# A change to a kernel

A Trainium2 kernel in raw Bass. Each change is traced through the code before it is run; then its result is given, and at the end why.

## The inputs

From the reference program:

~~~python
kernel_name = 'mk_gnn_resnorm_d1_gnn_r32_7b1ed2'
~~~

The reference program's inputs, by name, type and shape:

~~~text
x: float32 [50000, 160]
src: int32 [50000]
dst: int32 [50000]
edge_attr_16: float32 [50000, 16]
edge_attr_4: float32 [50000, 4]
node_vec1: float32 [50000, 1]
L0_gnn_Wfc1: float32 [16, 64]
L0_gnn_Wfc2: float32 [64, 192]
L0_gnn_Wsc0: float32 [64, 64]
L0_gnn_Wsc1: float32 [32, 32]
L0_gnn_Wl1_0: float32 [64, 64]
L0_gnn_Wl1_1: float32 [32, 32]
L0_gnn_Wl2_s: float32 [96, 64]
L0_gnn_Wl2_v: float32 [96, 32]
L0_gnn_Wa: float32 [96, 1]
~~~

## The kernel

This version passes the check below. Parts that the changes do not touch are left out, as marked.

~~~python
from contextlib import ExitStack
import concourse.bass as bass
from concourse import mybir
P = 128
F32 = mybir.dt.float32
I32 = mybir.dt.int32
ALU = mybir.AluOpType
ACT = mybir.ActivationFunctionType
AX_X = mybir.AxisListType.X
MUL0, MUL1 = 64, 32
VEC = 3 * MUL1
D = MUL0 + VEC
FC_IN, FC_H = 16, 64
HID = MUL0 + MUL1
BLOCK = 8
PAIRS = BLOCK // 2
GROUP = 4
RING = 4
REST = 6
EPS = 1e-5
XW = 1 + D
QX = XW
GW = XW + MUL1
GATE, CNT, LABEL = 0, 1 + D, 2 + D
SW = 2 + D
AW = 3 + D
WP = 64
WC_ROWS = 3
WINDOW = WC_ROWS * WP
Y_C = 1 + D
YW = Y_C + 1 + MUL0
W_H = 0
W_W = W_H + PAIRS * P
W_E0 = W_W + 4 * P
W_E1 = W_E0 + P
W_Y0 = W_E1 + P
W_YB = W_Y0 + 2 * (1 + MUL0)
W_Y1 = W_YB + 2 * MUL1
W_SA = W_Y1 + VEC + 1 + MUL0
W_SB = W_SA + P
WC = W_SB + P
LAST = D - P
def gnn_kernel(nc, table, x_g, src_t, dst_t, dst_rows, sh_t, ea_t, weights, out):
    NP = table.shape[0]
    T = src_t.shape[1]
    NB = T // BLOCK
    NQ = T // 2
    NG = NP // (P * GROUP)
    NT = NP // P
    EP = T * P
    BASE = EP + WINDOW
    ROWS = NP + P
    FILL = max(f for f in range(1, 9) if ROWS // P % f == 0)
    CH = 4
# ... lines 55 to 58 left out
    rows = nc.dram_tensor("rows", [BASE + ROWS, AW], F32, kind="Internal").ap()
    starts_dram = nc.dram_tensor("starts_dram", [CH * P], F32, kind="Internal").ap()
    with ExitStack() as ctx:
        def sb(name, shape, dt=F32):
            return ctx.enter_context(nc.sbuf_tensor(name, shape, dt))
        def sem(name):
            return ctx.enter_context(nc.semaphore(name))
        ps = ctx.enter_context(nc.psum_tensor("ps", [P, 8, 512], F32))
        wt = sb("wt", [P, WC])
# ... lines 68 to 74 left out
        dsts_i = sb("dsts_i", [P, T], I32)
        dsts = sb("dsts", [P, T])
        shs = sb("shs", [P, T, 4])
        eas = sb("eas", [P, NB, P])
        zeros = sb("zeros", [P, FILL, AW])
        pads = sb("pads", [WP, WC_ROWS, AW])
        heads_i = sb("heads_i", [1, T], I32)
        heads = sb("heads", [1, T])
        bound = sb("bound", [P, CH])
        seq = sb("seq", [P, 2, T], I32)
        greater = sb("greater", [P, T])
        wrong = sb("wrong", [P, 1])
        below = sb("below", [P, CH, T])
        tiles_below = sb("tiles_below", [P, CH])
        at_tile = sb("at_tile", [P, CH])
        at_tile_i = sb("at_tile_i", [P, CH], I32)
# ... lines 91 to 118 left out
        h_sb = sb("h_sb", [P, 2, P])
# ... lines 120 to 141 left out
        rstd = sb("rstd", [P, RING, GROUP])
        shift = sb("shift", [P, RING, GROUP])
        t_ps = ps[:, 0, 0:3 * P].rearrange("p (c e) -> p c e", e=P)
        h_ps = ps[:, 1, 0:P]
        e_ps = ps[:, 2, 0:3 * P].rearrange("p (c e) -> p c e", e=P)
        w_ps = ps[:, 3, :].rearrange("p (c e) -> p c e", e=P)
        y_ps = ps[:, 4, 0:2 * YW].rearrange("p (s w) -> p s w", s=2)
        yb_ps = ps[:, 5, 0:2 * MUL1].rearrange("p (s w) -> p s w", s=2)
        heads_ps = ps[:, 6, 0:T]
        wrong_ps = ps[0:1, 7, 0:1]
        g_ps = ps[:, 7, 0:SW]
        xt_ps = ps[:, 0:2, :].rearrange("p c (k e) -> p (c k) e", e=P)
        agg_ps = [ps[:, n:n + 2, :].rearrange("p c (k e) -> p (c k) e", k=2) for n in (2, 6)]
# ... lines 155 to 157 left out
        tables_in = sem("tables_in")
        rest_in = sem("rest_in")
        weights_in = sem("weights_in")
        order_in = sem("order_in")
        consts_set = sem("consts_set")
        consts_ready = sem("consts_ready")
        iotas_set = sem("iotas_set")
# ... lines 165 to 173 left out
        heads_ready = sem("heads_ready")
        heads_spread = sem("heads_spread")
        below_ready = sem("below_ready")
# ... lines 177 to 187 left out
        wrong_summed = sem("wrong_summed")
# ... lines 189 to 202 left out
        h_ready = sem("h_ready")
        h_out = sem("h_out")
        e_ready = sem("e_ready")
        e_out = sem("e_out")
        w_ready = sem("w_ready")
# ... lines 208 to 250 left out
        block = ctx.enter_context(nc.Block())
        def edge_steps(engine, step, between={}):
            for i in range(2):
                for j in range(PAIRS):
                    step(i, j)
                    if (i, j) in between:
                        between[i, j]()
            with engine.Fori(2, NB) as i:
                for j in range(PAIRS):
                    step(i, j)
            if NB in between:
                between[NB]()
            for j in range(3):
                step(NB, j)
        def alive(i, j, behind):
            return not isinstance(i, int) or 0 <= PAIRS * i + j - behind < NQ
        def has(i, j, behind):
            return not isinstance(i, int) or PAIRS * i + j - behind >= 0
        def done(i, j, behind=0):
            return PAIRS * i + (j - behind + 1)
        def node_steps(engine, step):
            for g in range(2 * RING):
                step(g // RING, g % RING)
            with engine.Fori(2, NG // RING) as i:
                for b in range(RING):
                    step(i, b)
            for g in range(NG // RING * RING, NG + 8):
                step(g // RING, g % RING)
        def group_alive(i, b, behind):
            return not isinstance(i, int) or 0 <= RING * i + b - behind < NG
        def group_has(i, b, behind):
            return not isinstance(i, int) or RING * i + b - behind >= 0
        def groups(i, b, behind=0):
            return RING * i + (b - behind + 1)
        def side(h):
            return slice(h * WP, (h + 1) * WP)
        def block_rows(ap, first):
            return ap[bass.ds(first * P, P), :]
        @block.sync
        def _(sp):
            first = slice(0, 2 * BLOCK * 4), slice(0, 2 * P)
            rest = slice(2 * BLOCK * 4, T * 4)
            sh_all = shs[:].rearrange("p t m -> p (t m)")
            ea_all = eas[:].rearrange("p b e -> p (b e)")
            sp.dma_start(srcs[:], src_t).then_inc(srcs_in, 16)
            sp.dma_start(wt[:], weights).then_inc(weights_in, 16)
            sp.dma_start(ea_all[:, first[1]], ea_t[:, first[1]]).then_inc(weights_in, 16)
            sp.dma_start(sh_all[:, first[0]], sh_t[:, first[0]]).then_inc(tables_in, 16)
            sp.dma_start(dsts_i[:], dst_t).then_inc(tables_in, 16)
            with nc.allow_non_contiguous_dma("one number of each tile of edges, once"):
                sp.dma_start(heads_i[:].unsqueeze(2),
                             dst_rows[0:EP].rearrange("(o t p) -> o t p", o=1, p=P)[:, :, 0:1]
                             ).then_inc(order_in, 16)
            for n in range(2):
                sp.dma_start(seq[:, n, :], dst_rows[n:n + EP].rearrange("(p k) -> p k", p=P)
                             ).then_inc(order_in, 16)
            sp.wait_ge(gathered[BLOCK - 1], 16)
            sp.dma_start(sh_all[:, rest], sh_t[:, rest]).then_inc(rest_in, 16)
            for n in range(REST):
                part = slice((2 + (NB - 2) * n // REST) * P, (2 + (NB - 2) * (n + 1) // REST) * P)
                sp.dma_start(ea_all[:, part], ea_t[:, part]).then_inc(rest_in, 16)
            sp.wait_ge(pads_ready, 1)
            sp.dma_start(rows[EP:BASE, :].rearrange("(p c) w -> p (c w)", c=WC_ROWS),
                         pads[:].rearrange("p c w -> p (c w)")).then_inc(pads_out, 16)
            def store_messages(i):
                for half in range(2):
                    sp.wait_ge(msg_ready, PAIRS * i + (2 * half + 2))
                    sp.dma_start(
                        rows[bass.ds(i * (BLOCK * P) + half * (4 * P), 4 * P), :].rearrange(
                            "(p n) w -> p (n w)", n=4),
                        msg[:, 4 * half:4 * half + 4, :].rearrange("p n w -> p (n w)")
                    ).then_inc(messages_out[half], 16)
            store_messages(0)
            sp.wait_ge(starts_ready, 1)
            with nc.allow_non_contiguous_dma("one number of each tile of nodes, once"):
                sp.dma_start(starts_dram.rearrange("(c p o) -> p c o", p=P, o=1),
# ... lines 327 to 330 left out
            for b in range(RING):
                sp.dma_start(xin[:, b].rearrange("p k w -> p (k w)"), block_rows(x_g, b)
                             ).then_inc(x_in[b], 16)
            with sp.Fori(1, NB) as i:
                store_messages(i)
            sp.wait_ge(prepared, 1)
            is_general = sp.value_load(general_i[0:1, 0:1], min_val=0, max_val=1)
            for half in range(2):
                sp.wait_ge(messages_out[half], 16 * NB)
            sp.wait_ge(pads_out, 16)
            with sp.If(is_general != 0):
# ... lines 342 to 351 left out
                def load_tile(t):
                    sp.dma_start(g_msg[:], rows[bass.ds(t * P, P), :]).then_inc(g_loaded, 16)
                    sp.dma_start(g_dst[:], dst_rows[bass.ds(t * P, P)].partition_broadcast(P)
                                 ).then_inc(g_loaded, 16)
# ... lines 356 to 359 left out
                sp.wait_ge(g_added, 16 * T)
            def step(i, b):
                if group_alive(i, b, 0):
                    _, firsts = nc.values_load_multi_w_load_instructions(
                        start_i[0:1, bass.ds((RING * i + b) * GROUP, GROUP)],
                        engines=[mybir.EngineType.SP], min_val=0, max_val=BASE + NP - P,
                        skip_runtime_bounds_check_because="a start is a count of edges, or the first "
                        "of a tile's own rows")
                    if group_has(i, b, RING):
                        sp.wait_ge(agg_done, groups(i, b, RING))
                    for k, first in enumerate(firsts):
                        sp.dma_start(win[side(k // 2), b, k % 2].rearrange("p c w -> p (c w)"),
                                     rows[bass.ds(first, WINDOW), :].rearrange(
                                         "(p c) w -> p (c w)", c=WC_ROWS)
                                     ).then_inc(win_in[b], 16)
                    if group_has(i, b, RING):
                        sp.wait_ge(pre_ready, groups(i, b, RING))
                        sp.wait_ge(ra_ready, groups(i, b, RING))
                        sp.dma_start(xin[:, b].rearrange("p k w -> p (k w)"),
                                     block_rows(x_g, RING * i + b)).then_inc(x_in[b], 16)
                if b % 2 == 1 and group_alive(i, b, 8):
                    sp.wait_ge(fin_ready, groups(i, b, 8))
                    sp.dma_start(block_rows(out, i * (RING // 2) + (b - 9) // 2),
                                 fin[:, b - 1:b + 1].rearrange("p g k w -> p (g k w)")
                                 ).then_inc(stored[b // 2], 16)
# ... lines 385 to 388 left out
        def _(pool):
# ... lines 390 to 421 left out
            def step(i, j):
                if not alive(i, j, 0):
                    return
                if j % 2 == 0:
                    for n in range(4):
                        if has(i, j, PAIRS):
                            pool.wait_ge(gathered[2 * j + n], 16 * i)
                    nc.gpsimd.tensor_copy(src_now[:, 2 * j:2 * j + 4],
                                          srcs[:, bass.ds(i * BLOCK + 2 * j, 4)]
                                          ).then_inc(src_ready, 1)
                    pool.wait_ge(src_ready, 2 * i + (j // 2 + 1))
                if has(i, j, PAIRS):
                    pool.wait_ge(t_ready, done(i, j, PAIRS))
                pool.sem_inc(gather_go, 1)
                for n in (2 * j, 2 * j + 1):
                    pool.indirect_dma_start(
                        out=gat[:, n, 0:XW], out_offset=None, in_=table,
                        in_offset=bass.IndirectOffsetOnAxis(ap=src_now[:, n:n + 1], axis=0)
                    ).then_inc(gathered[n], 16)
            def find_windows():
                pool.wait_ge(at_tile_i_ready, 1)
                for c in range(CH):
                    pool.indirect_dma_start(
                        out=picked[:, c, :], out_offset=None,
                        in_=dst_rows.rearrange("(t p) -> t p", p=P),
                        in_offset=bass.IndirectOffsetOnAxis(ap=at_tile_i[:, c:c + 1], axis=0)
                    ).then_inc(picked_in, 16)
            edge_steps(pool, step, {(0, 1): more_constants, (1, 3): find_windows})
            pool.wait_ge(prepared, 1)
            with pool.If(pool.value_load(general_i[0:1, 0:1], min_val=0, max_val=1) != 0):
                with pool.Fori(0, T) as t:
# ... lines 453 to 455 left out
                    pool.indirect_dma_start(
                        out=rows, out_offset=bass.IndirectOffsetOnAxis(ap=g_row[:, 0:1], axis=0),
                        in_=g_sum[:], in_offset=None, compute_op=ALU.add).then_inc(g_added, 16)
            def step(i, b):
                b0, b3 = b % 2, (b - 3) % 2
                if group_alive(i, b, 0):
                    pool.wait_ge(x_in[b], 16 * (i + 1))
                    if group_has(i, b, 2):
                        pool.wait_ge(xt_ready, groups(i, b, 2))
                    nc.gpsimd.tensor_tensor(
                        xa[:, b0, GROUP, :].rearrange("p (k w) -> p k w", k=GROUP),
                        xin[:, b, :, 1 + P:XW],
                        xin[:, b, :, 0:1].broadcast_to([P, GROUP, LAST]), ALU.mult)
                    nc.gpsimd.tensor_tensor(
                        xa[:, b0, 0:GROUP, :], xin[:, b, :, 1:1 + P],
                        xin[:, b, :, 0:1].broadcast_to([P, GROUP, P]), ALU.mult
                    ).then_inc(xa_ready, 1)
                    pool.wait_ge(win_in[b], 16 * GROUP * (i + 1))
                    if group_has(i, b, 2):
                        pool.wait_ge(hot_ready, groups(i, b, 2))
                    nc.gpsimd.tensor_tensor(
                        lab[:, b0], win[:, b, :, :, LABEL],
                        tile_base[:, bass.ds((RING * i + b) * 2, 2)].unsqueeze(2)
                        .broadcast_to([P, 2, WC_ROWS]), ALU.subtract).then_inc(lab_ready, 1)
                if group_alive(i, b, 3):
                    slot = (b - 3) % RING
                    pool.wait_ge(agg_ready, groups(i, b, 3))
                    pool.wait_ge(pre_ready, groups(i, b, 3))
                    if group_has(i, b, 3 + RING):
                        pool.wait_ge(fin_ready, groups(i, b, 3 + RING))
                    nc.gpsimd.tensor_tensor(res[:, slot], agg[:, b3], pre[:, b3], ALU.add
                                            ).then_inc(res_ready, 1)
            node_steps(pool, step)
        @block.tensor
        def _(pe):
            pe.wait_ge(weights_in, 32)
            pe.wait_ge(consts_ready, 4)
            pe.wait_ge(wy_ready, 6)
            def step(i, j):
                b0, b1, b2 = j % 2, (j - 1) % 2, (j - 2) % 2
                if alive(i, j, 0):
                    if has(i, j, 1):
                        pe.wait_ge(t_out, done(i, j, 1))
                    pe.wait_ge(q_ready, done(i, j))
                    nc.tensor.transpose(t_ps[:, 0, :],
                                        x0[:, b0].rearrange("p s w -> p (s w)"), ident[:])
                    for s in range(2):
                        last = nc.tensor.transpose(t_ps[:, 1 + s, :],
                                                   gat[:, 2 * j + s, 1 + MUL0:GW], ident[:])
                    last.then_inc(t_ready, 1)
                    if has(i, j, 1):
                        pe.wait_ge(h_out, done(i, j, 1))
                    nc.tensor.matmul(h_ps, wt[:, W_H + j * P:W_H + (j + 1) * P],
                                     eas[:, i, :] if isinstance(i, int)
                                     else eas[:, bass.ds(i, 1), :].squeeze(1),
                                     start=True, stop=True).then_inc(h_ready, 1)
                if alive(i, j, 1):
                    pe.wait_ge(t_out, done(i, j, 1))
                    if has(i, j, 2):
                        pe.wait_ge(e_out, done(i, j, 2))
                    nc.tensor.matmul(e_ps[:, 0, :], wt[:, W_E0:W_E0 + P], t_sb[:, b1, 0, :],
                                     start=True, stop=True)
                    nc.tensor.matmul(e_ps[:, 1:3, :].rearrange("p s e -> p (s e)"),
                                     wt[:, W_E1:W_E1 + P],
                                     t_sb[:, b1, 1:3, :].rearrange("p s e -> p (s e)"),
                                     start=True, stop=True).then_inc(e_ready, 1)
                    pe.wait_ge(h_out, done(i, j, 1))
                    if has(i, j, 2):
                        pe.wait_ge(mid_ready, done(i, j, 2))
                    for c in range(4):
                        w = W_W + c * P
                        last = nc.tensor.matmul(w_ps[:, c, :], wt[:, w:w + P], h_sb[:, b1, :],
                                                start=True, stop=True)
                    last.then_inc(w_ready, 1)
                if alive(i, j, 2):
                    pe.wait_ge(mid_ready, done(i, j, 2))
                    if has(i, j, 3):
                        pe.wait_ge(msg_ready, done(i, j, 3))
                    nc.tensor.matmul(y_ps[:, :, 0:1 + MUL0], mid[:, b2, 0, :],
                                     wy[:, 0:W_YB - W_Y0], start=True, stop=True)
                    nc.tensor.matmul(yb_ps.rearrange("p s w -> p (s w)"), mid[:, b2, 1, :],
                                     wy[:, W_YB - W_Y0:W_Y1 - W_Y0], start=True, stop=True)
                    for s in range(2):
                        last = nc.tensor.matmul(y_ps[:, s, 1 + MUL0:YW], mid[:, b2, 2 + s, :],
                                                wy[:, W_Y1 - W_Y0:W_SA - W_Y0],
                                                start=True, stop=True)
                    last.then_inc(y_ready, 1)
            def spread_heads():
                pe.wait_ge(heads_ready, 1)
                nc.tensor.matmul(heads_ps, ones[0:1, :], heads[:], start=True,
                                 stop=True).then_inc(heads_spread, 1)
                pe.wait_ge(wrong_ready, 1)
                nc.tensor.matmul(wrong_ps, wrong[:], ones[:, 0:1], start=True,
                                 stop=True).then_inc(wrong_summed, 1)
            def wait_rest():
                pe.wait_ge(rest_in, 16 + 16 * REST)
            edge_steps(pe, step, {(0, 2): spread_heads, (1, 3): wait_rest})
            pe.wait_ge(prepared, 1)
            with pe.If(pe.value_load(general_i[0:1, 0:1], min_val=0, max_val=1) != 0):
                with pe.Fori(0, T) as t:
                    pe.wait_ge(g_same_ready, t + 1)
                    nc.tensor.matmul(g_ps, g_same[:], g_msg[:, 0:SW], start=True,
                                     stop=True).then_inc(g_summed, 1)
            def step(i, b):
                if group_alive(i, b, 0):
                    if group_has(i, b, 1):
                        pe.wait_ge(xt_out, groups(i, b, 1))
                    pe.wait_ge(xa_ready, groups(i, b))
                    for k in range(GROUP + 1):
                        last = nc.tensor.transpose(xt_ps[:, k, :], xa[:, b % 2, k, :], ident[:])
                    last.then_inc(xt_ready, 1)
                if group_alive(i, b, 1):
                    b1 = (b - 1) % 2
                    pe.wait_ge(hot_ready, groups(i, b, 1))
                    if group_has(i, b, 3):
                        pe.wait_ge(agg_ready, groups(i, b, 3))
                    for k in range(2):
                        for c in range(WC_ROWS):
                            for h in range(2):
                                last = nc.tensor.matmul(
                                    agg_ps[b1][:, 2 * h + k, 0:SW], hot[side(h), b1, k, c, :],
                                    win[side(h), (b - 1) % RING, k, c, 0:SW],
                                    start=c == 0, stop=c == WC_ROWS - 1)
                    last.then_inc(agg_done, 1)
                    pe.wait_ge(xt_out, groups(i, b, 1))
                    if group_has(i, b, 2):
                        pe.wait_ge(pre_ready, groups(i, b, 2))
                    for k in range(GROUP):
                        nc.tensor.matmul(sca_ps[:, k, :], xt[:, b1, k, :],
                                         wy[:, W_SA - W_Y0:W_SB - W_Y0], start=True, stop=True)
                    last = nc.tensor.matmul(scb_ps.rearrange("p k w -> p (k w)"),
                                            xt[:, b1, GROUP, :],
                                            wy[:, W_SB - W_Y0:WC - W_Y0], start=True, stop=True)
                    last.then_inc(sc_ready, 1)
            pe.wait_ge(msg_ready, NQ)
            node_steps(pe, step)
        @block.scalar
        def _(act):
            act.wait_ge(consts_ready, 4)
            nc.scalar.activation(std[:, 0, 0:1], eps[:], ACT.Silu).then_inc(table_ready, 1)
            def step(i, j):
                b0, b1, b2 = j % 2, (j - 1) % 2, (j - 2) % 2
                if alive(i, j, 0):
                    act.wait_ge(t_ready, done(i, j))
                    if has(i, j, 2):
                        act.wait_ge(e_ready, done(i, j, 2))
                    nc.scalar.activation(t_sb[:, b0].rearrange("p c e -> p (c e)"),
                                         t_ps.rearrange("p c e -> p (c e)"),
                                         ACT.Copy).then_inc(t_out, 1)
                    act.wait_ge(h_ready, done(i, j))
                    if has(i, j, 2):
                        act.wait_ge(w_ready, done(i, j, 2))
                    nc.scalar.activation(h_sb[:, b0, :], h_ps, ACT.Silu,
                                         scale=FC_IN ** -0.5).then_inc(h_out, 1)
                if alive(i, j, 1):
                    act.wait_ge(e_ready, done(i, j, 1))
                    if has(i, j, 3):
                        act.wait_ge(mid_ready, done(i, j, 3))
                    nc.scalar.activation(e_sb[:, b1].rearrange("p c e -> p (c e)"),
                                         e_ps.rearrange("p c e -> p (c e)"),
                                         ACT.Copy).then_inc(e_out, 1)
                if alive(i, j, 2):
                    act.wait_ge(y_ready, done(i, j, 2))
                    if has(i, j, 4):
                        act.wait_ge(msg_ready, done(i, j, 4))
                    nc.scalar.activation(z[:, b2, :, 0:1 + MUL0], y_ps[:, :, Y_C:YW],
                                         ACT.Copy).then_inc(zc_ready, 1)
            edge_steps(act, step)
            def step(i, b):
                b0, b1 = b % 2, (b - 1) % 2
                if group_alive(i, b, 5):
                    past = (b - 5) % RING
                    act.wait_ge(stats_ready, groups(i, b, 5))
                    if group_has(i, b, 5 + RING):
                        act.wait_ge(rstd_ready, groups(i, b, 5 + RING))
                    else:
                        act.wait_ge(table_ready, 1)
                    nc.scalar.activation(std[:, past], stats[:, past, :, 2], ACT.Sqrt,
                                         scale=1.0 / D, bias=eps[:, 0:1]).then_inc(std_ready, 1)
                if group_alive(i, b, 0):
                    act.wait_ge(xt_ready, groups(i, b))
                    if group_has(i, b, 2):
                        act.wait_ge(sc_ready, groups(i, b, 2))
                    nc.scalar.activation(xt[:, b0, 0:GROUP].rearrange("p k e -> p (k e)"),
                                         ps[:, 0, :], ACT.Copy)
                    nc.scalar.activation(xt[:, b0, GROUP], xt_ps[:, GROUP, :], ACT.Copy
                                         ).then_inc(xt_out, 1)
                if group_alive(i, b, 2):
                    act.wait_ge(coef_ready, groups(i, b, 2))
                    if group_has(i, b, 4):
                        act.wait_ge(res_ready, groups(i, b, 4))
                    for k in range(GROUP):
                        last = nc.scalar.activation(agg[:, b0, k, :], agg_ps[b0][:, k, 1:1 + D],
                                                    ACT.Copy, scale=coef[:, b0, k:k + 1])
                    last.then_inc(agg_ready, 1)
                if group_alive(i, b, 5):
                    act.wait_ge(shift_ready, groups(i, b, 5))
                    if past % 2 == 0 and group_has(i, b, 5 + RING):
                        act.wait_ge(stored[past // 2], 16 * (i + (b - 5 - past) // RING))
                    for k in range(GROUP):
                        last = nc.scalar.activation(fin[:, past, k, :], res[:, past, k, :],
                                                    ACT.Identity, bias=shift[:, past, k:k + 1],
                                                    scale=rstd[:, past, k:k + 1])
                    last.then_inc(fin_ready, 1)
            node_steps(act, step)
        @block.vector
        def _(dve):
            dve.wait_ge(weights_in, 32)
            nc.vector.tensor_scalar(wy[:, 0:W_Y1 - W_Y0], wt[:, W_Y0:W_Y1], inv_fc * inv8 * inv96,
                                    None, ALU.mult).then_inc(wy_ready, 1)
            nc.vector.tensor_scalar(wy[0:VEC, W_Y1 - W_Y0:W_SA - W_Y0], wt[0:VEC, W_Y1:W_SA],
# ... lines 667 to 674 left out
            nc.vector.tensor_scalar(wy[:, W_SB - W_Y0:WC - W_Y0], wt[:, W_SB:WC], inv32,
                                    None, ALU.mult).then_inc(wy_ready, 1)
            dve.wait_ge(tables_in, 32)
            nc.vector.tensor_copy(dsts[:], dsts_i[:]).then_inc(dsts_ready, 1)
            dve.wait_ge(consts_ready, 4)
            dve.wait_ge(dsts_ready, 1)
            def at(i, j):
                return bass.ds(i * BLOCK + 2 * j, 2)
            def step(i, j):
                b0, b1 = j % 2, (j - 1) % 2
                i3 = i if j == 3 else i - 1
                j3 = (j - 3) % PAIRS
                n = 2 * j
                if alive(i, j, 0):
                    if has(i, j, PAIRS):
                        dve.wait_ge(msg_ready, done(i, j, PAIRS))
                    for s in range(2):
                        dve.wait_ge(gathered[n + s], 16 * (i + 1))
# ... lines 693 to 712 left out
                if alive(i, j, 2):
                    dve.wait_ge(w_ready, done(i, j, 2))
                    dve.wait_ge(e_out, done(i, j, 2))
                    if has(i, j, 4):
                        dve.wait_ge(y_ready, done(i, j, 4))
# ... lines 718 to 737 left out
                if alive(i, j, 3):
                    dve.wait_ge(zb_ready, done(i, j, 3))
                    dve.wait_ge(zc_ready, done(i, j, 3))
                    for s in range(2):
                        last = nc.vector.scalar_tensor_tensor(
                            out=msg[:, 2 * j3 + s, 0:1 + D], in0=y_ps[:, s, 0:Y_C],
                            scalar=sha[:, j3, s, 0:1], in1=z[:, b1, s, :],
                            op0=ALU.mult, op1=ALU.add)
                    last.then_inc(msg_ready, 1)
            def prepare_order():
                dve.wait_ge(order_in, 48)
                nc.vector.tensor_copy(heads[:], heads_i[:]).then_inc(heads_ready, 1)
                nc.vector.tensor_tensor(greater[:], seq[:, 0, :], seq[:, 1, :],
                                        ALU.is_gt).then_inc(greater_ready, 1)
                dve.wait_ge(iotas_set, 7)
                for ap in (column, tile_base, bound, node_base, g_label, g_spare):
                    nc.vector.tensor_copy(ap[:], ap[:].bitcast(I32)).then_inc(iotas_ready, 1)
                dve.wait_ge(greater_ready, 1)
                nc.vector.tensor_reduce(wrong[:], greater[:], AX_X, ALU.add
                                        ).then_inc(wrong_ready, 1)
            def prepare_tiles():
                dve.wait_ge(heads_spread, 1)
                dve.wait_ge(iotas_ready, 6)
                for c in range(CH):
                    last = nc.vector.tensor_scalar(below[:, c, :], heads_ps, bound[:, c:c + 1],
                                                   None, ALU.is_lt)
                last.then_inc(below_ready, 1)
                dve.wait_ge(below_ready, 1)
                nc.vector.tensor_reduce(tiles_below[:], below[:], AX_X, ALU.add
                                        ).then_inc(tiles_below_ready, 1)
                dve.wait_ge(tiles_below_ready, 1)
                nc.vector.tensor_scalar(at_tile[:], tiles_below[:], -1.0, 0.0, ALU.add, ALU.max
                                        ).then_inc(at_tile_ready, 1)
                dve.wait_ge(at_tile_ready, 1)
                nc.vector.tensor_copy(at_tile_i[:], at_tile[:]).then_inc(at_tile_i_ready, 1)
            def clear():
                nc.vector.memset(zeros[:], 0.0).then_inc(zeros_set, 1)
                nc.vector.memset(g_sum[:], 0.0).then_inc(zeros_set, 1)
            def prepare_starts():
                dve.wait_ge(rest_in, 16 + 16 * REST)
                dve.wait_ge(picked_in, 16 * CH)
                nc.vector.tensor_tensor(picked_below[:], picked[:],
                                        bound[:].unsqueeze(2).broadcast_to([P, CH, P]),
                                        ALU.is_lt).then_inc(picked_below_ready, 1)
                dve.wait_ge(picked_below_ready, 1)
                nc.vector.tensor_reduce(in_tile[:], picked_below[:], AX_X, ALU.add
                                        ).then_inc(in_tile_ready, 1)
                dve.wait_ge(in_tile_ready, 1)
                nc.vector.scalar_tensor_tensor(out=starts[:], in0=at_tile[:], scalar=float(P),
                                               in1=in_tile[:], op0=ALU.mult, op1=ALU.add
                                               ).then_inc(starts_ready, 1)
            def prepare_flag():
# ... lines 790 to 793 left out
                nc.vector.tensor_reduce(widest[:], widths[:], AX_X, ALU.max
                                        ).then_inc(widest_ready, 1)
                dve.wait_ge(widest_ready, 1)
                dve.wait_ge(wrong_summed, 1)
                nc.vector.scalar_tensor_tensor(out=general[:], in0=widest[:],
                                               scalar=float(WINDOW), in1=wrong_ps,
                                               op0=ALU.is_gt, op1=ALU.add
                                               ).then_inc(over_ready, 1)
                dve.wait_ge(over_ready, 1)
# ... lines 803 to 841 left out
            def take_stats(b, c):
                return nc.vector.bn_stats(
                    stats[:, b, 2 * c:2 * c + 2, :].rearrange("p k n -> p (k n)"),
                    res[:, b, 2 * c:2 * c + 2, :].rearrange("p k w -> p w k"))
            def step(i, b):
                b0, past = b % 2, (b - 5) % RING
                if group_alive(i, b, 2):
                    slot = (b - 2) % RING
                    g = groups(i, b, 2)
                    dve.wait_ge(agg_done, g)
                    nc.vector.tensor_scalar(cnt[:, b0], agg_ps[b0][:, :, CNT], 1.0, None,
                                            ALU.max).then_inc(cnt_ready, 1)
                    dve.wait_ge(sc_ready, g)
                    if group_has(i, b, 4):
                        dve.wait_ge(res_ready, groups(i, b, 4))
                    for sc, n, w in ((sca_ps, 0, P), (scb_ps, P, LAST)):
                        last = nc.vector.tensor_tensor(
                            pre[:, b0, :, n:n + w], sc, xin[:, slot, :, 1 + n:1 + n + w], ALU.add)
                    last.then_inc(pre_ready, 1)
                    dve.wait_ge(cnt_ready, g)
                    nc.vector.reciprocal(rcnt[:, b0], cnt[:, b0]).then_inc(rcnt_ready, 1)
                if group_alive(i, b, 4):
                    dve.wait_ge(res_ready, groups(i, b, 4))
                    if group_has(i, b, 4 + RING):
                        dve.wait_ge(shift_ready, groups(i, b, 4 + RING))
                    take_stats(b, 0)
                if group_alive(i, b, 2):
                    dve.wait_ge(rcnt_ready, g)
                    nc.vector.tensor_tensor(ra[:, b0], rcnt[:, b0], xin[:, slot, :, 0],
                                            ALU.mult).then_inc(ra_ready, 1)
                if group_alive(i, b, 4):
                    take_stats(b, 1).then_inc(stats_ready, 1)
                if group_alive(i, b, 2):
                    dve.wait_ge(ra_ready, g)
                    nc.vector.tensor_tensor(rr[:, b0], ra[:, b0], ra[:, b0],
                                            ALU.mult).then_inc(rr_ready, 1)
                if group_alive(i, b, 5):
                    dve.wait_ge(std_ready, groups(i, b, 5))
                    if group_has(i, b, 5 + RING):
                        dve.wait_ge(fin_ready, groups(i, b, 5 + RING))
                    nc.vector.reciprocal(rstd[:, past], std[:, past]).then_inc(rstd_ready, 1)
                if group_alive(i, b, 2):
                    dve.wait_ge(rr_ready, g)
                    nc.vector.tensor_tensor(coef[:, b0], rr[:, b0], agg_ps[b0][:, :, GATE],
                                            ALU.mult).then_inc(coef_ready, 1)
                if group_alive(i, b, 0):
                    dve.wait_ge(lab_ready, groups(i, b))
                    if group_has(i, b, 2):
                        dve.wait_ge(agg_done, groups(i, b, 2))
                    nc.vector.tensor_tensor(
                        hot[:, b0].rearrange("p k c e -> p (k c) e"),
                        column[:].unsqueeze(1).broadcast_to([P, 2 * WC_ROWS, P]),
                        lab[:, b0].rearrange("p k c -> p (k c)").unsqueeze(2)
                        .broadcast_to([P, 2 * WC_ROWS, P]), ALU.is_equal).then_inc(hot_ready, 1)
                if group_alive(i, b, 5):
                    dve.wait_ge(rstd_ready, groups(i, b, 5))
                    nc.vector.scalar_tensor_tensor(
                        out=shift[:, past], in0=stats[:, past, :, 1], scalar=-1.0,
                        in1=rstd[:, past], op0=ALU.mult, op1=ALU.mult
                    ).then_inc(shift_ready, 1)
            node_steps(dve, step)
def pack_weights(np, Wfc1, Wfc2, Wsc0, Wsc1, Wl1_0, Wl1_1, Wl2_s, Wl2_v, Wa):
    w = np.zeros((P, WC), np.float32)
    for pair in range(PAIRS):
        for s in range(2):
            row = (2 * pair + s) * FC_IN
            col = W_H + pair * P + s * FC_H
            w[row:row + FC_IN, col:col + FC_H] = Wfc1
    for s in range(2):
        half = slice(s * MUL0, (s + 1) * MUL0)
# ... lines 912 to 915 left out
        col = W_W + (2 + s) * P
# ... lines 917 to 928 left out
        part = slice(MUL0 + n * MUL1, MUL0 + (n + 1) * MUL1)
        w[part, W_SA + part.start:W_SA + part.stop] = Wsc1
    for n in range(4):
        part = slice(n * MUL1, (n + 1) * MUL1)
# ... lines 933 to 937 left out
def by_component(v):
    return v.reshape(-1, MUL1, 3).transpose(0, 2, 1).reshape(-1, VEC)
def unpack(out):
    out = out.reshape(-1, P, 2 * GROUP, D).transpose(0, 2, 1, 3).reshape(-1, D).copy()
    out[:, MUL0:] = out[:, MUL0:].reshape(-1, 3, MUL1).transpose(0, 2, 1).reshape(-1, VEC)
    return out
def kernel(x, src, dst, edge_attr_16, edge_attr_4, node_vec1, **weights):
# ... lines 945 to 950 left out
    N, E = x.shape[0], src.shape[0]
    NP = (N // (2 * GROUP * P) + 1) * 2 * GROUP * P
    T = -(-E // (BLOCK * P)) * BLOCK
    EP = T * P
    def rows(v, n, fill=0):
        return np.concatenate([v, np.full((n - v.shape[0],) + v.shape[1:], fill, v.dtype)])
    def tiles(v):
        v = v.reshape(T // 4, P, 4, -1).transpose(1, 0, 2, 3)
        return np.ascontiguousarray(v).reshape(P, -1)
    def by_group(v, n):
        return np.ascontiguousarray(v.reshape(-1, n, P, v.shape[1]).transpose(0, 2, 1, 3)
                                    ).reshape(v.shape[0] // n, -1)
# ... lines 963 to 970 left out
        "sh_t": tiles(rows(sh, EP)),
# ... lines 972 to 977 left out
    args = [nc.dram_tensor(name, v.shape, mybir.dt.from_np(v.dtype), kind="ExternalInput").ap()
            for name, v in arrays.items()]
    out = nc.dram_tensor("out", (NP // (2 * GROUP), 2 * GROUP * D), F32, kind="ExternalOutput").ap()
# ... lines 981 to 984 left out
~~~

## The check

Each version is built for the chip and then run in the instruction-level simulator with its race detector on. The run must end, and the outputs must be finite and agree with the reference within bounds. A version can fail by a data race, a semaphore race, a deadlock, NaN or inf, wrong values, a read of memory that it has not written, or a refusal by the build. The simulator fills memory that was never written with NaN and refuses most reads of bytes that still belong to an earlier tile. The race detector takes semaphore waits and drains, with what follows from them, as order. Queue order serves between TensorE's matmuls and transposes, except in the row-tile case below; on another engine it does not order a compute instruction's write after an earlier compute instruction's read, whatever the distance. It also counts as data races, when nothing orders them, two engines on one PSUM bank and 32-partition quadrant, reads included; two matmuls from different row tiles of one tiling mode into one bank and quadrant; and two Pool instructions in which different Q7 cores both read or both write the same 16 partitions, the cores being counted from each operand's start partition. A wait on an engine's compute instruction covers its earlier compute instructions. Most reads of SBUF or PSUM bytes last written under another tensor's name are refused, padding included.

## Change 1, to the kernel above

~~~diff
--- before.py
+++ after.py
@@ -16,7 +16,7 @@
 PAIRS = BLOCK // 2
 GROUP = 4
 RING = 4
-REST = 6
+EDGE_ROWS = 2 * FC_IN
 EPS = 1e-5
 XW = 1 + D
 QX = XW
@@ -30,7 +30,7 @@
 Y_C = 1 + D
 YW = Y_C + 1 + MUL0
 W_H = 0
-W_W = W_H + PAIRS * P
+W_W = W_H + P
 W_E0 = W_W + 4 * P
 W_E1 = W_E0 + P
 W_Y0 = W_E1 + P
@@ -75,7 +75,7 @@
         dsts_i = sb("dsts_i", [P, T], I32)
         dsts = sb("dsts", [P, T])
         shs = sb("shs", [P, T, 4])
-        eas = sb("eas", [P, NB, P])
+        eas = sb("eas", [P, P])
         zeros = sb("zeros", [P, FILL, AW])
         pads = sb("pads", [WP, WC_ROWS, AW])
         heads_i = sb("heads_i", [1, T], I32)
@@ -84,6 +84,7 @@
         seq = sb("seq", [P, 2, T], I32)
         greater = sb("greater", [P, T])
         wrong = sb("wrong", [P, 1])
+        wrong_sum = sb("wrong_sum", [1, 1])
         below = sb("below", [P, CH, T])
         tiles_below = sb("tiles_below", [P, CH])
         at_tile = sb("at_tile", [P, CH])
@@ -142,13 +143,13 @@
         rstd = sb("rstd", [P, RING, GROUP])
         shift = sb("shift", [P, RING, GROUP])
         t_ps = ps[:, 0, 0:3 * P].rearrange("p (c e) -> p c e", e=P)
-        h_ps = ps[:, 1, 0:P]
+        h_ps = [ps[:, n, 3 * P:4 * P] for n in (2, 1, 6, 7)]
         e_ps = ps[:, 2, 0:3 * P].rearrange("p (c e) -> p c e", e=P)
         w_ps = ps[:, 3, :].rearrange("p (c e) -> p c e", e=P)
         y_ps = ps[:, 4, 0:2 * YW].rearrange("p (s w) -> p s w", s=2)
         yb_ps = ps[:, 5, 0:2 * MUL1].rearrange("p (s w) -> p s w", s=2)
         heads_ps = ps[:, 6, 0:T]
-        wrong_ps = ps[0:1, 7, 0:1]
+        wrong_ps = ps[0:1, 6, T:T + 1]
         g_ps = ps[:, 7, 0:SW]
         xt_ps = ps[:, 0:2, :].rearrange("p c (k e) -> p (c k) e", e=P)
         agg_ps = [ps[:, n:n + 2, :].rearrange("p c (k e) -> p (c k) e", k=2) for n in (2, 6)]
@@ -158,6 +159,7 @@
         tables_in = sem("tables_in")
         rest_in = sem("rest_in")
         weights_in = sem("weights_in")
+        ea_in = sem("ea_in")
         order_in = sem("order_in")
         consts_set = sem("consts_set")
         consts_ready = sem("consts_ready")
@@ -288,14 +290,13 @@
             return ap[bass.ds(first * P, P), :]
         @block.sync
         def _(sp):
-            first = slice(0, 2 * BLOCK * 4), slice(0, 2 * P)
+            first = slice(0, 2 * BLOCK * 4)
             rest = slice(2 * BLOCK * 4, T * 4)
             sh_all = shs[:].rearrange("p t m -> p (t m)")
-            ea_all = eas[:].rearrange("p b e -> p (b e)")
             sp.dma_start(srcs[:], src_t).then_inc(srcs_in, 16)
             sp.dma_start(wt[:], weights).then_inc(weights_in, 16)
-            sp.dma_start(ea_all[:, first[1]], ea_t[:, first[1]]).then_inc(weights_in, 16)
-            sp.dma_start(sh_all[:, first[0]], sh_t[:, first[0]]).then_inc(tables_in, 16)
+            sp.dma_start(eas[:], ea_t[:, 0:P]).then_inc(ea_in, 16)
+            sp.dma_start(sh_all[:, first], sh_t[:, first]).then_inc(tables_in, 16)
             sp.dma_start(dsts_i[:], dst_t).then_inc(tables_in, 16)
             with nc.allow_non_contiguous_dma("one number of each tile of edges, once"):
                 sp.dma_start(heads_i[:].unsqueeze(2),
@@ -306,21 +307,24 @@
                              ).then_inc(order_in, 16)
             sp.wait_ge(gathered[BLOCK - 1], 16)
             sp.dma_start(sh_all[:, rest], sh_t[:, rest]).then_inc(rest_in, 16)
-            for n in range(REST):
-                part = slice((2 + (NB - 2) * n // REST) * P, (2 + (NB - 2) * (n + 1) // REST) * P)
-                sp.dma_start(ea_all[:, part], ea_t[:, part]).then_inc(rest_in, 16)
+            def load_edges(n):
+                sp.wait_ge(h_ready, n)
+                sp.dma_start(eas[:], ea_t[:, bass.ds(n * P, P)]).then_inc(ea_in, 16)
+            load_edges(1)
             sp.wait_ge(pads_ready, 1)
             sp.dma_start(rows[EP:BASE, :].rearrange("(p c) w -> p (c w)", c=WC_ROWS),
                          pads[:].rearrange("p c w -> p (c w)")).then_inc(pads_out, 16)
-            def store_messages(i):
+            def store_messages(i, ahead):
                 for half in range(2):
+                    if half == 1 and ahead:
+                        load_edges(i + 2)
                     sp.wait_ge(msg_ready, PAIRS * i + (2 * half + 2))
                     sp.dma_start(
                         rows[bass.ds(i * (BLOCK * P) + half * (4 * P), 4 * P), :].rearrange(
                             "(p n) w -> p (n w)", n=4),
                         msg[:, 4 * half:4 * half + 4, :].rearrange("p n w -> p (n w)")
                     ).then_inc(messages_out[half], 16)
-            store_messages(0)
+            store_messages(0, True)
             sp.wait_ge(starts_ready, 1)
             with nc.allow_non_contiguous_dma("one number of each tile of nodes, once"):
                 sp.dma_start(starts_dram.rearrange("(c p o) -> p c o", p=P, o=1),
@@ -331,8 +335,10 @@
             for b in range(RING):
                 sp.dma_start(xin[:, b].rearrange("p k w -> p (k w)"), block_rows(x_g, b)
                              ).then_inc(x_in[b], 16)
-            with sp.Fori(1, NB) as i:
-                store_messages(i)
+            with sp.Fori(1, NB - 2) as i:
+                store_messages(i, True)
+            for i in range(NB - 2, NB):
+                store_messages(i, False)
             sp.wait_ge(prepared, 1)
             is_general = sp.value_load(general_i[0:1, 0:1], min_val=0, max_val=1)
             for half in range(2):
@@ -488,11 +494,24 @@
             node_steps(pool, step)
         @block.tensor
         def _(pe):
-            pe.wait_ge(weights_in, 32)
+            pe.wait_ge(weights_in, 16)
             pe.wait_ge(consts_ready, 4)
             pe.wait_ge(wy_ready, 6)
             def step(i, j):
                 b0, b1, b2 = j % 2, (j - 1) % 2, (j - 2) % 2
+                if j == 0 and alive(i, j, 0):
+                    pe.wait_ge(ea_in, 16 * (i + 1))
+                    if has(i, j, 1):
+                        pe.wait_ge(h_out, done(i, j, 1))
+                    if has(i, j, 2):
+                        pe.wait_ge(e_out, done(i, j, 2))
+                    if isinstance(i, int) and i == 1:
+                        pe.wait_ge(below_ready, 2)
+                    for n in range(PAIRS):
+                        pair = slice(n * EDGE_ROWS, (n + 1) * EDGE_ROWS)
+                        last = nc.tensor.matmul(h_ps[n], wt[pair, W_H:W_H + P], eas[pair, :],
+                                                start=True, stop=True)
+                    last.then_inc(h_ready, 1)
                 if alive(i, j, 0):
                     if has(i, j, 1):
                         pe.wait_ge(t_out, done(i, j, 1))
@@ -503,14 +522,10 @@
                         last = nc.tensor.transpose(t_ps[:, 1 + s, :],
                                                    gat[:, 2 * j + s, 1 + MUL0:GW], ident[:])
                     last.then_inc(t_ready, 1)
-                    if has(i, j, 1):
-                        pe.wait_ge(h_out, done(i, j, 1))
-                    nc.tensor.matmul(h_ps, wt[:, W_H + j * P:W_H + (j + 1) * P],
-                                     eas[:, i, :] if isinstance(i, int)
-                                     else eas[:, bass.ds(i, 1), :].squeeze(1),
-                                     start=True, stop=True).then_inc(h_ready, 1)
                 if alive(i, j, 1):
                     pe.wait_ge(t_out, done(i, j, 1))
+                    if j == 0 and alive(i, j, 0):
+                        pe.wait_ge(h_out, done(i, j))
                     if has(i, j, 2):
                         pe.wait_ge(e_out, done(i, j, 2))
                     nc.tensor.matmul(e_ps[:, 0, :], wt[:, W_E0:W_E0 + P], t_sb[:, b1, 0, :],
@@ -542,14 +557,13 @@
                     last.then_inc(y_ready, 1)
             def spread_heads():
                 pe.wait_ge(heads_ready, 1)
+                pe.wait_ge(h_out, 3)
                 nc.tensor.matmul(heads_ps, ones[0:1, :], heads[:], start=True,
                                  stop=True).then_inc(heads_spread, 1)
                 pe.wait_ge(wrong_ready, 1)
                 nc.tensor.matmul(wrong_ps, wrong[:], ones[:, 0:1], start=True,
                                  stop=True).then_inc(wrong_summed, 1)
-            def wait_rest():
-                pe.wait_ge(rest_in, 16 + 16 * REST)
-            edge_steps(pe, step, {(0, 2): spread_heads, (1, 3): wait_rest})
+            edge_steps(pe, step, {(0, 2): spread_heads})
             pe.wait_ge(prepared, 1)
             with pe.If(pe.value_load(general_i[0:1, 0:1], min_val=0, max_val=1) != 0):
                 with pe.Fori(0, T) as t:
@@ -595,18 +609,23 @@
             nc.scalar.activation(std[:, 0, 0:1], eps[:], ACT.Silu).then_inc(table_ready, 1)
             def step(i, j):
                 b0, b1, b2 = j % 2, (j - 1) % 2, (j - 2) % 2
+                def layer():
+                    act.wait_ge(h_ready, i + 1)
+                    if has(i, j, 2):
+                        act.wait_ge(w_ready, done(i, j, 2))
+                    nc.scalar.activation(h_sb[:, b0, :], h_ps[j], ACT.Silu,
+                                         scale=FC_IN ** -0.5).then_inc(h_out, 1)
                 if alive(i, j, 0):
+                    if j == 0:
+                        layer()
                     act.wait_ge(t_ready, done(i, j))
                     if has(i, j, 2):
                         act.wait_ge(e_ready, done(i, j, 2))
                     nc.scalar.activation(t_sb[:, b0].rearrange("p c e -> p (c e)"),
                                          t_ps.rearrange("p c e -> p (c e)"),
                                          ACT.Copy).then_inc(t_out, 1)
-                    act.wait_ge(h_ready, done(i, j))
-                    if has(i, j, 2):
-                        act.wait_ge(w_ready, done(i, j, 2))
-                    nc.scalar.activation(h_sb[:, b0, :], h_ps, ACT.Silu,
-                                         scale=FC_IN ** -0.5).then_inc(h_out, 1)
+                    if j > 0:
+                        layer()
                 if alive(i, j, 1):
                     act.wait_ge(e_ready, done(i, j, 1))
                     if has(i, j, 3):
@@ -660,7 +679,7 @@
             node_steps(act, step)
         @block.vector
         def _(dve):
-            dve.wait_ge(weights_in, 32)
+            dve.wait_ge(weights_in, 16)
             nc.vector.tensor_scalar(wy[:, 0:W_Y1 - W_Y0], wt[:, W_Y0:W_Y1], inv_fc * inv8 * inv96,
                                     None, ALU.mult).then_inc(wy_ready, 1)
             nc.vector.tensor_scalar(wy[0:VEC, W_Y1 - W_Y0:W_SA - W_Y0], wt[0:VEC, W_Y1:W_SA],
@@ -756,13 +775,15 @@
                 nc.vector.tensor_reduce(wrong[:], greater[:], AX_X, ALU.add
                                         ).then_inc(wrong_ready, 1)
             def prepare_tiles():
+                dve.wait_ge(wrong_summed, 1)
+                nc.vector.tensor_copy(wrong_sum[:], wrong_ps).then_inc(below_ready, 1)
                 dve.wait_ge(heads_spread, 1)
                 dve.wait_ge(iotas_ready, 6)
                 for c in range(CH):
                     last = nc.vector.tensor_scalar(below[:, c, :], heads_ps, bound[:, c:c + 1],
                                                    None, ALU.is_lt)
                 last.then_inc(below_ready, 1)
-                dve.wait_ge(below_ready, 1)
+                dve.wait_ge(below_ready, 2)
                 nc.vector.tensor_reduce(tiles_below[:], below[:], AX_X, ALU.add
                                         ).then_inc(tiles_below_ready, 1)
                 dve.wait_ge(tiles_below_ready, 1)
@@ -774,7 +795,7 @@
                 nc.vector.memset(zeros[:], 0.0).then_inc(zeros_set, 1)
                 nc.vector.memset(g_sum[:], 0.0).then_inc(zeros_set, 1)
             def prepare_starts():
-                dve.wait_ge(rest_in, 16 + 16 * REST)
+                dve.wait_ge(rest_in, 16)
                 dve.wait_ge(picked_in, 16 * CH)
                 nc.vector.tensor_tensor(picked_below[:], picked[:],
                                         bound[:].unsqueeze(2).broadcast_to([P, CH, P]),
@@ -794,9 +815,8 @@
                 nc.vector.tensor_reduce(widest[:], widths[:], AX_X, ALU.max
                                         ).then_inc(widest_ready, 1)
                 dve.wait_ge(widest_ready, 1)
-                dve.wait_ge(wrong_summed, 1)
                 nc.vector.scalar_tensor_tensor(out=general[:], in0=widest[:],
-                                               scalar=float(WINDOW), in1=wrong_ps,
+                                               scalar=float(WINDOW), in1=wrong_sum[:],
                                                op0=ALU.is_gt, op1=ALU.add
                                                ).then_inc(over_ready, 1)
                 dve.wait_ge(over_ready, 1)
@@ -905,7 +925,7 @@
     for pair in range(PAIRS):
         for s in range(2):
             row = (2 * pair + s) * FC_IN
-            col = W_H + pair * P + s * FC_H
+            col = W_H + s * FC_H
             w[row:row + FC_IN, col:col + FC_H] = Wfc1
     for s in range(2):
         half = slice(s * MUL0, (s + 1) * MUL0)
~~~

### Trace

1. The diff, in order.
- `EDGE_ROWS = 32` replaces `REST`. `W_W = W_H + P`, so later weight columns move down by 384.
- `eas` shrinks to [P, P], one block. `wrong_sum` [1, 1] is new.
- `h_ps` becomes four regions, columns 384:512 of banks 2, 1, 6, 7. `wrong_ps` moves to bank 6, column T.
- Semaphore `ea_in` is new. `weights_in` gets one DMA.
- SP: `load_edges(n)`; `store_messages(i, ahead)`; the loop is split at NB - 2.
- PE: four K=32 matmuls per block at j = 0, with new waits on `ea_in`, `h_out`, `e_out` and `below_ready`. `spread_heads` waits `h_out` 3. `wait_rest` goes.
- ACT: `layer()` comes before the `t_ps` copy at j = 0, after it otherwise.
- DVE: `weights_in` 16, `wrong_sum` copy, `below_ready` 2, `rest_in` 16, `wrong_sum[:]` as `in1`.
- `pack_weights`: `col = W_H + s * FC_H`.

2. Weights and values. Pair n, half s, has rows (2n+s)*16, so pair 0 uses rows 0:32 and pair 3 rows 96:128. Columns are s*64. The matmul takes `wt[pair, W_H:W_H + P]` and `eas[pair, :]` with `pair` = 32n:32n+32. Old pair columns were zero outside those rows, so the sum is the same. Different pairs now share columns but not rows. `wy` slices subtract `W_Y0`, and `wt` is [P, WC], so the shift is consistent. Some `pack_weights` lines are left out; the printed ones use the W_ names.

3. Legality of K=32 operands at partitions 0, 32, 64, 96. The Trainium skill's tensor engine page gives 0/32/64/96 as row tile positions, with both operands starting there. `wt` and `eas` start on the same partition. Output is 128 fp32 columns within one bank.

4. Do the four row tiles collide? They run concurrently but write banks 2, 1, 6, 7, one each. Only the last increments `h_ready`; the same page states that matmuls finish in program order even across tiles, so `h_ready` covers all four.

5. Bank 2, shared by `h_ps[0]` and `e_ps`. At (1,0) PE waits `e_out` done(1,0,2) = 3; the E matmuls issued so far are pairs 0..2, the last in step (0,3). ACT has finished reading all. Then pair 3's E matmul waits `h_out` done(1,0) = 5, which is ACT's read of `h_ps[0]` for block 1. For i = 0, step (0,0) has no E part; at (0,1) PE waits `t_out` 1, and ACT's layer precedes that copy, so it is covered. Middle block 5: `e_out` 19, `h_out` 21. Step (NB,0) writes no h, so it needs no new wait.

6. Does `pe.wait_ge(h_out, done(i, j))` in the middle of (i,0) hang? ACT's layer(i,0) needs `h_ready` i+1, already issued, and `w_ready` 4i-1, issued by step (i-1,3). ACT's step (i-1,3) needs only T, H, E, W and Y results of PE steps up to (i-1,3), and DVE results of earlier pairs. Had the layer stayed after the `t_ps` copy, it would still work, since T precedes the wait. No cycle.

7. Banks 1 and 7. Each is read by ACT at j = 1 and 3, and rewritten next block after `h_out` 4i, which covers all four reads. `g_ps` and the node groups come after step (NB,0), which waits `h_out` NQ. Closed.

8. Bank 6: block 0's `h_ps[2]`, then heads, wrong, then block 1's `h_ps[2]`. Heads waits `h_out` 3, ACT's read of `h_ps[2]`. ACT reaches it from PE's results up to (0,2): T 3, E 1, W 1. This also orders row tile 64 before the K=1 matmul on row tile 0. `wrong_ps` is a K=128 write after it on the PE queue; its start flag clears bits, not heads data. DVE waits `wrong_summed` before either read, so no PE write overlaps. At (1,0) PE waits `below_ready` 2: first the `wrong_sum` copy, then the last `below` op, both DVE. ACT's block 1 read follows PE. Column T needs T+1 within 512; T's value is not printed.

9. Can that `below_ready` wait deadlock? DVE's `edge_steps` call is in a left-out span, so the placement of `prepare_tiles` is unseen. DVE through (1,0) needs `w_ready` 3, `e_out` 3 and Y for pair 1, all from PE up to (0,3), so a placement from (0,2) to (1,0) closes. At (1,1) DVE needs `w_ready` 4, from PE (1,0) behind the wait; a placement after (1,1) would hang. This cannot be settled from the print and remains a risk.

10. `wrong_sum`. DVE writes it with `below_ready` +1 and waits 2 before the reduce, so it is complete long before `prepare_flag` reads it. Both it and the one-row `wrong_ps` sit at partition 0. The DVE instruction now has SBUF input instead of PSUM, legal.

11. `eas` reuse. The first DMA brings `ea_in` to 16; PE (0,0) waits 16. `load_edges(1)` waits `h_ready` 1, then 32; `load_edges(2)` waits `h_ready` 2, which implies PE saw 32. Two loads are never in flight together, so shared counts are exact, and PE's reads finish before each overwrite. `Fori(1, NB - 2)` loads 3..NB-1; with loads 0, 1, 2 each block is loaded once. The tail stores blocks NB-2 and NB-1 without loading.

12. Does SP order hang? In `store_messages(i, True)` SP waits msg 4i+2, then `h_ready` i+2, from PE (i+1,0), then msg 4i+4. PE (i+1,0) needs PE (i,3), whose waits include mid 4i+2 and msg 4i+1. Half 1 of block i, not yet stored, would only gate block i+1's half 1 messages. For i = 0: `h_ready` 2 and msg 2 and 4. Middle i = 5: msg 22, `h_ready` 7, msg 24. Closed.

13. `load_edges(3)` stands after SP's `starts_ready` wait. PE (3,0) needs it. `prepare_starts` has no slot inside the loop; placed at (1,3) or earlier, it needs PE only up to (1,2) plus Pool's picks after (1,3), with `t_ready` 4. Placing it at NB would hold back store of block 1 too, so later messages could not reuse `msg`. The actual placement is left out, but that last point makes the end placement unlikely.

14. Removed waits. `wt` is still behind `weights_in` 16, now its only DMA. PE's `rest_in` guarded only `eas`, now on `ea_in`. DVE's `rest_in` 16 equals the one DMA of `shs`. `h_sb` writes still wait `w_ready`, and W matmuls still wait `h_out`.

15. Weighing: no certain fault in the printed code. The riskiest new access is `h_ps[2]` in bank 6 beside heads and wrong; `pe.wait_ge(h_out, 3)` and `pe.wait_ge(below_ready, 2)` close it. The leftover risk is a hang from the unseen place of `prepare_tiles`. The forecast is a pass.

Verdict before the run: it passes the check (chance of passing: 84 in 100).

### Result

The version passed the check. It also gave the right result on a Trainium2 chip.

## Why change 1 passed

A near version failed with a data race:

~~~text
PsumBankConflict: PSUM bank conflict (core 0): Activation READ(ps) and the earlier PE WRITE(ps) both use PSUM bank 6, partitions 0-31, and nothing orders them: the earlier instruction is PE instruction #30 and engine Activation is only synchronized with PE instructions through #19.
Prior Instruction I-1196 :  PE Matmult wait:S[heads_ready]>=1 out=[dt.float32@ps_set+3072:[[4096, 128], [1, 392]]] in=[dt.float32@heads_set:[[392, 1], [1, 392]], dt.float32@ones_set:[[128, 1], [1, 128]]] start_tensor_calc=True stop_tensor_calc=True tile_size=(32, 128) tile_position=(0, 0)  update:S[heads_spread]++1
[cut]
~~~

From that version to this one:

~~~diff
--- before.py
+++ after.py
@@ -150,5 +150,5 @@
         yb_ps = ps[:, 5, 0:2 * MUL1].rearrange("p (s w) -> p s w", s=2)
         heads_ps = ps[:, 6, 0:T]
-        wrong_ps = ps[0:1, 7, 0:1]
+        wrong_ps = ps[0:1, 6, T:T + 1]
         g_ps = ps[:, 7, 0:SW]
         xt_ps = ps[:, 0:2, :].rearrange("p c (k e) -> p (c k) e", e=P)
@@ -558,4 +558,5 @@
             def spread_heads():
                 pe.wait_ge(heads_ready, 1)
+                pe.wait_ge(h_out, 3)
                 nc.tensor.matmul(heads_ps, ones[0:1, :], heads[:], start=True,
                                  stop=True).then_inc(heads_spread, 1)
~~~

The easiest place to break was PSUM bank 6. `h_ps[2]` occupies its columns 384:512, and `heads_ps` is `ps[:, 6, 0:T]`. The message prints 392 columns, so T is 392 and columns 384 to 391 are shared. `wrong_ps` at column 392 also lies inside `h_ps[2]`.

In `spread_heads`, `pe.wait_ge(h_out, 3)` holds the heads matmul until the third Silu has read `h_ps[2]`. The near version lacked that line. Its heads matmul waited only on `heads_ready`, and the message reports that PE write against an Activation read in bank 6, partitions 0-31, with nothing ordering them. The deciding rule, from the check and the PSUM page, is that two engines on one bank and quadrant need an order, whatever the columns.

The near version also kept `wrong_ps` in bank 7, beside `h_ps[3]`, whose read is `h_out` 4. Moving it to bank 6 likely removes a second such conflict (not run alone). On the other side, `pe.wait_ge(below_ready, 2)` keeps block 1's `h_ps[2]` behind both DVE reads, the `wrong_sum` copy and the last `below` operation.

The trace in hindsight. The forecast was right. Step 8 decided it: it names the wait that the near version lacked and the `below_ready` wait on the other side. It left T open; 392 puts `wrong_ps` at column 392, within the bank.
Step 6, "it would still work": false beyond the hang question. At (0,1) PE's E matmul into bank 2 waits only for `t_out` 1, so with the layer after that copy nothing would order it behind ACT's `h_ps[0]` read. Step 5 relies on the printed order.
Steps 9 and 13 rested on the left-out DVE placement, and step 13's "unlikely" was a guess. Step 12's account of what an unstored half gates also used unseen lines. The completed run settles these hang doubts for this version.

To carry over. When a matmul output is moved into a PSUM bank that a one-time matmul also uses, check for a wait on the other engine's last read before each overwrite, in both directions, and count by bank and quadrant rather than by column.
